# A change to a kernel

A Trainium2 kernel in raw Bass. Each change is traced through the code before it is run; then its result is given, and at the end why.

## The inputs

The reference program's inputs, by name, type and shape:

~~~text
x: float32 [1354, 256]
adj: float32 [1354, 1354]
L0_gnn_W: float32 [256, 256]
L0_gnn_b: float32 [256]
L0_ffn_and_w1: float32 [160, 160]
L0_ffn_and_b1: float32 [160]
L0_ffn_and_w2: float32 [160, 160]
L0_ffn_and_b2: float32 [160]
L0_ffn_or_w1: float32 [160, 160]
L0_ffn_or_b1: float32 [160]
L0_ffn_or_w2: float32 [160, 160]
L0_ffn_or_b2: float32 [160]
L0_ffn_xor_w1: float32 [160, 160]
L0_ffn_xor_b1: float32 [160]
L0_ffn_xor_w2: float32 [160, 160]
L0_ffn_xor_b2: float32 [160]
L1_gnn_weight: float32 [256, 256]
L1_gnn_bias: float32 [256]
L1_gnn_node_w: float32 [256, 1]
L1_gnn_edge_w: float32 [256, 256]
L1_ffn_Wr: float32 [256, 8]
L1_ffn_br: float32 [8]
L1_ffn_W1: float32 [8, 256, 1024]
L1_ffn_b1: float32 [8, 1024]
L1_ffn_W2: float32 [8, 1024, 256]
L1_ffn_b2: float32 [8, 256]
L2_gnn_W: float32 [512, 256]
L2_gnn_a_w: float32 [256]
L2_gnn_a_b: float32 []
L2_gnn_fc_w: float32 [256, 256]
L2_gnn_fc_b: float32 [256]
L2_ffn_Wg: float32 [256, 8]
L2_ffn_Wgu: float32 [8, 256, 1024]
L2_ffn_bgu: float32 [8, 1024]
L2_ffn_Wd: float32 [8, 512, 256]
L2_ffn_bd: float32 [8, 256]
L3_gnn_W_stack: float32 [2, 256, 512]
L3_ffn_ln_scale: float32 [256]
L3_ffn_ln_bias: float32 [256]
L3_ffn_shared_in_w: float32 [1024, 256]
L3_ffn_shared_out_w: float32 [256, 512]
L3_ffn_shared_out_b: float32 [256]
L3_ffn_expert_in_w: float32 [1024, 256]
L3_ffn_expert_out_weight: float32 [8, 256, 512]
L3_ffn_expert_out_bias: float32 [8, 256]
L3_ffn_group_gate_w: float32 [2, 256]
L3_ffn_expert_gate_w: float32 [8, 256]
L3_ffn_group_bias: float32 [2]
L3_ffn_expert_bias: float32 [8]
~~~

## The kernel

This version passes the check below. Parts that the changes do not touch are left out, as marked.

~~~python
from contextlib import ExitStack
import concourse.bass as bass
from concourse import mybir
F32, F32R, BF16 = mybir.dt.float32, mybir.dt.float32r, mybir.dt.bfloat16
I32, U32 = mybir.dt.int32, mybir.dt.uint32
ALU = mybir.AluOpType
ACT = mybir.ActivationFunctionType
AX = mybir.AxisListType
P = 128
N = 1354
D = 256
KD = D // P
TILES = -(-N // P)
# ... lines 14 to 16 left out
CHUNKS = [(a, min(BANK, N - a)) for a in range(0, N, BANK)]
PCHUNKS = [(a, min(BANK, NP - a)) for a in range(0, NP, BANK)]
# ... lines 19 to 27 left out
NPROB, NADJ, NPT, RING = 3, 3, 3, 4
GE = 160
STAGES = ("L0_gnn", "L0_ffn", "L1_gnn", "L1_ffn", "L2_gnn", "L2_ffn", "L3_gnn", "L3_ffn")
def build(nc, d, out, stages=STAGES):
    with ExitStack() as ctx:
        def sem(name):
            return ctx.enter_context(nc.semaphore(name))
        base = (nc.sbuf_base + 31) // 32 * 32
        top = nc.sbuf_usable_end
        class Area:
            def __init__(self, at):
                self.at = at
            def __call__(self, name, shape, dt=F32):
# ... lines 41 to 43 left out
                t = nc.alloc_sbuf_tensor_at(name, list(shape), dt, offset=self.at)
                self.at += (words * (2 if dt == BF16 else 4) + 31) // 32 * 32
                assert self.at <= top, (name, self.at, top)
                return t
        keep = Area(base)
        resid = keep("resid", [P, TILES, D])
        normed_at = keep.at
        normed = keep("normed", [P, TILES, D])
# ... lines 52 to 88 left out
        nib_w = keep("nib_w", [64, 2 * GE + 2])
# ... lines 90 to 102 left out
        shared_at = keep.at
# ... lines 104 to 107 left out
        w_hi = g0("w_hi", [P, KD, 2 * D + 2], F32R)
        w_lo = g0("w_lo", [P, KD, 2 * D + 2], F32R)
        ATTENTION_BYTES = 4 * (TILES * D * 2 + KD * NP * 2 + NPROB * NP + NADJ * N + 2 * NPT * BANK + N + 4 * D) + 512
        g = Area((top - ATTENTION_BYTES) // 32 * 32)
        attention_at = g.at
        made = Area(attention_at)
        before = made("before", [P, P])
        values_hi = g("values_hi", [P, TILES, D], F32R)
        values_lo = g("values_lo", [P, TILES, D], F32R)
        q_hi = g("q_hi", [P, KD, NP], F32R)
        q_lo = g("q_lo", [P, KD, NP], F32R)
        probs = g("probs", [P, NPROB, NP])
        adj_rows = g("adj_rows", [P, NADJ, N])
        pt_hi = g("pt_hi", [P, NPT, BANK], F32R)
        pt_lo = g("pt_lo", [P, NPT, BANK], F32R)
        mask_bias = g("mask_bias", [P, 2, N], BF16)
        bias_row = g("bias_row", [P, D])
        biased = g("biased", [P, 3, D])
        k_at = (attention_at - 4 * (3 * N + D + 3 * KD * D + 2 * KD * P) - 512) // 32 * 32
        keys_at = attention_at - 4 * 2 * KD * NP
        g1 = Area(keys_at)
        k_hi = g1("k_hi", [P, KD, NP], F32R)
        k_lo = g1("k_lo", [P, KD, NP], F32R)
        g2 = Area(k_at)
        unscaled = g2("unscaled", [P, TILES, D])
        deg_part = g2("deg_part", [P, TILES, 12])
        g3 = Area(k_at)
        s2_row = g3("s2_row", [P, N])
        a_row = g3("a_row", [P, D])
        a_prod = g3("a_prod", [P, 2, KD, D], BF16)
        attn_w = g3("attn_w", [P, 2, KD])
        attn_raw = g3("attn_raw", [P, 2, KD, D])
        rep_hi = g3("rep_hi", [P, KD, P], F32R)
        rep_lo = g3("rep_lo", [P, KD, P], F32R)
        s1 = g3("s1", [P, TILES])
        s1_fifth = g3("s1_fifth", [P, TILES])
        ab = g3("ab", [P, 1])
        leaky = g3("leaky", [P, 2, N])
        assert g0.at <= min(k_at, keys_at) and max(g1.at, g2.at, g3.at) <= attention_at
        n = Area(shared_at)
        bit_w = n("bit_w", [P, TILES, 64])
        bits = n("bits", [P, TILES, 64])
        nib_max = n("nib_max", [P, TILES, 4])
        nib_rev = n("nib_rev", [P, TILES, 4])
        nib = n("nib", [P, TILES, 4])
        opf = n("opf", [P, TILES, 3])
        opn = n("opn", [P, TILES, 2])
        sel = n("sel", [P, TILES, 3])
        active = n("active", [P, TILES, 3])
# ... lines 157 to 165 stand in the diff
        m = Area(shared_at)
        expert_w = m("expert_w", [P, E * 4096])
        logits_t = Area(m.at)("logits_t", [E, NP])
        bias12 = m("bias12", [12, E, 2, P], BF16)
        bias3 = m("bias3", [3, E, D], BF16)
        block_of = m("block_of", [12, 4, P], BF16)
        block_of_f = m("block_of_f", [12, 4, P])
        assert m.at >= shared_at + 4 * E * 4096 + 4 * NP
        m_at = m.at
        mturned_hi = m("mturned_hi", [P, KD, NP], F32R)
        mturned_lo = m("mturned_lo", [P, KD, NP], F32R)
        m2 = Area(m_at)
        slot_x = m2("slot_x", [P, 2, D])
        slot_xt = m2("slot_xt", [P, 2, KD, P])
        slot_ht = m2("slot_ht", [P, 2, 1024])
        slot_y = m2("slot_y", [P, 2, D])
        slot_w = [m2("slot_w0", [P, KD, 1024]), Area(normed_at)("slot_w1", [P, KD, 1024])]
        slot_silu = Area(shared_at + 4 * E * 3072)("slot_silu", [P, BANK])
        m5 = Area(m_at + 4 * 4 * D)
        place_hot = m5("place_hot", [P, 2 * TILES, P], BF16)
        slot_hot = m5("slot_hot", [P, 2 * TILES, SLOTS], BF16)
        slot_vals = m5("slot_vals", [P, 2 * TILES, 2, SLOTS], BF16)
        m3 = Area(max(m.at, m2.at, m5.at))
        router_raw = m3("router_raw", [P, KD, E])
        router_hi = m3("router_hi", [P, KD, E], F32R)
        router_lo = m3("router_lo", [P, KD, E], F32R)
        router_b = m3("router_b", [P, E])
        split_f = m3("split_f", [80, 3, P])
        split_b = m3("split_b", [80, 3, P], BF16)
        m4 = Area(shared_at)
        gathered = m4("gathered", [P, TILES, 2, D])
        f = Area(shared_at)
        nat_in = f("nat_in", [P, 2, 8, D])
        nat_out = f("nat_out", [P, E + 1, KD, BANK])
        assert f.at <= keys_at, (f.at, keys_at)
        f1 = Area(shared_at)
        act_silu = f1("act_silu", [P, 2, BANK])
        act_h = f1("act_h", [P, 2, BANK])
        act_t_hi = f1("act_t_hi", [P, 2, BANK], F32R)
        act_t_lo = f1("act_t_lo", [P, 2, BANK], F32R)
        f_turned_hi = f1("f_turned_hi", [P, KD, NP], F32R)
        f_turned_lo = f1("f_turned_lo", [P, KD, NP], F32R)
        f.at = max(f.at, f1.at)
        in_hi = f("in_hi", [P, 2, KD, 1024], F32R)
        in_lo = f("in_lo", [P, 2, KD, 1024], F32R)
        out_hi = f("out_hi", [P, 4, 9 * D], F32R)
        out_lo = f("out_lo", [P, 4, 9 * D], F32R)
        gate_nat = f("gate_nat", [E + 2, D])
        gate_hi = f("gate_hi", [P, KD, E + 2], F32R)
# ... lines 215 to 224 left out
        f_logits_t = Area(f.at)("f_logits_t", [E + 2, NP])
        cnt_t = f("cnt_t", [E + 1, TILES, P])
        bias9 = f("bias9", [E + 1, D])
        psum = ctx.enter_context(nc.psum_tensor("psum", [P, 8, BANK], F32))
# ... lines 229 to 241 left out
        rows_normed = sem("rows_normed")
        block = ctx.enter_context(nc.Block())
        counts = {"v": 0, "s": 0, "p": 0, "norms": 0}
        def vstep(v, ins):
            counts["v"] += 1
            ins.then_inc(vector_step, 1)
            v.wait_ge(vector_step, counts["v"])
# ... lines 249 to 310 left out
                biased_ready=TILES + (x == "L2_gnn") if x in ("L0_gnn", "L2_gnn") else 0, leaky_used=TILES if x == "L2_gnn" else 0)
        gb = {}
        so_far, adj_so_far = {name: 0 for name in graph_counts("L0_gnn")}, [0] * NADJ
        for x in graph_layers:
            gb[x] = dict(adj_loaded=list(adj_so_far), **so_far)
            so_far = {name: so_far[name] + n_ for name, n_ in graph_counts(x).items()}
            adj_so_far = [adj_so_far[i] + 16 * len(range(i, TILES, NADJ)) for i in range(NADJ)]
        ml = {}
        for x in moe_layers:
            class sems:
                w_loaded = sem(f"{x}_w_loaded")
                r_loaded = sem(f"{x}_r_loaded")
                b_loaded = sem(f"{x}_b_loaded")
                b_split = sem(f"{x}_b_split")
                b_placed = sem(f"{x}_b_placed")
                b_spread = sem(f"{x}_b_spread")
                item_ready = sem(f"{x}_item_ready")
                item_hi = sem(f"{x}_item_hi")
                item_done = sem(f"{x}_item_done")
                logits = sem(f"{x}_logits")
                gap = sem(f"{x}_gap")
                gap_exp = sem(f"{x}_gap_exp")
                chosen = sem(f"{x}_chosen")
                counted = sem(f"{x}_counted")
                placed = sem(f"{x}_placed")
                rows_stored = sem(f"{x}_rows_stored")
                hot_ready = sem(f"{x}_hot_ready")
                mapped = sem(f"{x}_mapped")
                sources_ready = sem(f"{x}_sources_ready")
                x_loaded = [sem(f"{x}_x_loaded{i}") for i in range(2)]
                x_turned = sem(f"{x}_x_turned")
                w_kept_s = sem(f"{x}_w_kept_s")
                w_kept_v = sem(f"{x}_w_kept_v")
                xt_ready = sem(f"{x}_xt_ready")
                h_ready = sem(f"{x}_h_ready")
                h_kept_s = sem(f"{x}_h_kept_s")
                h_kept_v = sem(f"{x}_h_kept_v")
                y_ready = sem(f"{x}_y_ready")
                y_kept = sem(f"{x}_y_kept")
                y_stored = [sem(f"{x}_y_stored{i}") for i in range(2)]
            ml[x] = sems
        if moe_layers:
            y_loaded = [sem(f"y_loaded{i}") for i in range(NG)]
        class ns:
            w_zeroed = sem("nib_w_zeroed")
            w_loaded = sem("nib_w_loaded")
            feats_ready = sem("nib_feats_ready")
            turned = sem("nib_turned")
            turned_kept = sem("nib_turned_kept")
            hidden = sem("nib_hidden")
# ... lines 361 to 366 stand in the diff
            out_loaded = sem("f_out_loaded")
            item_ready = sem("f_item_ready")
            item_hi = sem("f_item_hi")
            item_done = sem("f_item_done")
            rows_ready = sem("f_rows_ready")
            exp_in = sem("f_exp_in")
            exp_out = sem("f_exp_out")
            cnt_ready = sem("f_cnt_ready")
            cnt_turned = sem("f_cnt_turned")
            cnt_kept = sem("f_cnt_kept")
            h_ready = sem("f_h_ready")
            silu = sem("f_silu")
            h_kept = sem("f_h_kept")
            h_turned = sem("f_h_turned")
            ht_hi = sem("f_ht_hi")
            ht_done = sem("f_ht_done")
            ht_used = sem("f_ht_used")
            y_ready = sem("f_y_ready")
            y_used = sem("f_y_used")
        def pairs(hi, lo):
            return lambda *ix: (hi[ix], lo[ix])
        def product(eng, o, lhs, rhs, start, stop):
            eng.matmul(o, lhs[0], rhs[0], start=start, stop=False)
            eng.matmul(o, lhs[0], rhs[1], start=False, stop=False)
            return eng.matmul(o, lhs[1], rhs[0], start=False, stop=stop)
        def row_stats(v, t):
            v.bn_stats(stats[:, t, :], resid[:, t, :])
        def norm_vector(v, src, index):
            vstep(v, v.engine_nop())
            for t in range(TILES):
                ins = v.bn_aggr(mean_var[:, t, :], stats[:, t, :])
            vstep(v, ins)
            v.tensor_scalar(var_eps[:], mean_var[:, :, 1], EPS, None, ALU.add).then_inc(var_ready, 1)
            v.wait_ge(std_ready, index + 1)
            vstep(v, v.reciprocal(rstd[:], std[:]))
            for t in range(TILES):
                v.tensor_scalar(normed[:, t, :], src[:, t, :], mean_var[:, t, 0:1], rstd[:, t:t + 1],
                                ALU.subtract, ALU.mult).then_inc(rows_normed, 1)
        def norm_scalar(a, index):
            a.wait_ge(var_ready, index + 1)
            a.activation(std[:], var_eps[:], ACT.Sqrt).then_inc(std_ready, 1)
        def ring_free(eng, done, k, start=0):
            if k >= RING:
                eng.wait_ge(done, start + k - RING + 1)
        def turn_tensor(pe, i, k, wait_rows):
            for j in range(min(2, TILES - i)):
                pe.wait_ge(rows_normed, wait_rows + i + j + 1)
                for kb in range(KD):
                    ins = pe.transpose(psum[:, k % RING, kb * 256 + j * P:kb * 256 + (j + 1) * P],
                                       normed[:, i + j, kb * P:(kb + 1) * P], ident[:])
# ... lines 417 to 424 left out
        def graph_tensor(pe, x, rows_base):
# ... lines 426 to 428 left out
            for k, it in enumerate(items):
# ... lines 430 to 432 left out
                if it[0] == "turn":
                    ins = turn_tensor(pe, it[1], k, rows_base)
# ... lines 435 to 522 left out
        def graph_scalar(a, x):
            s, b, items = gs, gb[x], graph_items(x)
            n_pe = 0
            for k, it in enumerate(items):
# ... lines 527 to 535 left out
                bank = psum[:, k % RING, :]
# ... lines 537 to 539 left out
                elif it[0] == "features":
                    _, dst, mb, c = it
                    at, width = PCHUNKS[c]
                    ins = a.copy((q_hi if dst == "q" else k_hi)[:, mb, at:at + width], bank[:, 0:width])
                elif it[0] == "values":
# ... lines 545 to 547 left out
                    else:
                        ins = a.copy(values_hi[:, it[1], :], bank[:, 0:D])
                else:
                    at, width = CHUNKS[it[1]]
                    ins = a.copy(s2_row[:, at:at + width], bank[:, 0:width])
# ... lines 553 to 586 left out
        def graph_vector(v, x):
# ... lines 588 to 603 left out
            def add_bias(t, k, nth):
                bank = psum[:, k % RING, :]
                v.wait_ge(s.w_loaded, b["w_loaded"] + 16 * w_dmas[x])
                v.wait_ge(s.item_ready, b["item_ready"] + nth)
                if x == "L2_gnn":
                    v.tensor_scalar(s1[:, t:t + 1], bank[:, D:D + 1], ab[:, 0:1], None, ALU.add)
                v.tensor_tensor(biased[:, t % 3, :], bank[:, 0:D], bias_row[:], ALU.add).then_inc(s.biased_ready, 1)
            for k, it in enumerate(items):
                bank = psum[:, k % RING, :]
# ... lines 613 to 632 left out
                elif it[0] == "features":
                    _, dst, mb, c = it
                    at, width = PCHUNKS[c]
                    h_, l_ = (q_hi, q_lo) if dst == "q" else (k_hi, k_lo)
                    ins = v.tensor_tensor(l_[:, mb, at:at + width], bank[:, 0:width],
                                          h_[:, mb, at:at + width].bitcast(F32), ALU.subtract)
                elif it[0] == "values":
                    t = it[1]
                    if x == "L1_gnn":
                        v.tensor_copy(node_logit[:, t:t + 1], bank[:, D:D + 1])
                    ins = v.tensor_tensor(values_lo[:, t, :], bank[:, 0:D], values_hi[:, t, :].bitcast(F32), ALU.subtract)
# ... lines 644 to 666 left out
            def front(r):
# ... lines 668 to 678 left out
                for c, (at, width) in enumerate(CHUNKS):
                    n_ = r * NG + c
                    v.wait_ge(s.scores_ready, b["scores_ready"] + n_ + 1)
                    bank = psum[:, n_ % RING, 0:width]
                    if masked:
                        ins = v.tensor_tensor_reduce(pr[:, at:at + width], bank, mb[:, at:at + width], 1.0, LOWEST,
                                                     ALU.add, ALU.max, chunk_max[:, r, c:c + 1])
                    else:
                        ins = v.tensor_scalar(pr[:, at:at + width], bank, 1.0, None, ALU.mult, ALU.max,
# ... lines 688 to 703 left out
            def back(r):
# ... lines 705 to 712 left out
                if x in ("L1_gnn", "L2_gnn"):
                    v.scalar_tensor_tensor(resid[:, r, :], o, row_scale[:, r:r + 1], resid[:, r, :],
                                           ALU.mult, ALU.add).then_inc(s.mixed_taken, 1)
                else:
                    ins = v.scalar_tensor_tensor(normed[:, r, :], o, row_scale[:, r:r + 1], normed[:, r, :],
# ... lines 718 to 720 left out
                    v.scalar_tensor_tensor(normed[:, r, :], normed[:, r, :], 0.01, normed[:, r, :],
                                           ALU.mult, ALU.max).then_inc(rows_normed, 1)
                    if x == "L3b":
                        v.wait_ge(rows_normed, counts["rows_end_" + x] - TILES + r + 1)
                        vstep(v, v.tensor_tensor(resid[:, r, :], resid[:, r, :], normed[:, r, :], ALU.add))
# ... lines 726 to 750 left out
            if x == "L0_gnn":
# ... lines 752 to 757 left out
                for t in range(TILES):
                    ins = v.scalar_tensor_tensor(resid[:, t, :], unscaled[:, t, :], row_scale[:, t:t + 1],
                                                 resid[:, t, :], ALU.mult, ALU.add)
# ... lines 761 to 763 left out
        def graph_pool(p, x):
# ... lines 765 to 768 left out
            if x == "L1_gnn":
# ... lines 770 to 773 left out
                for t in range(TILES):
                    ins = p.tensor_tensor(resid[:, t, :], resid[:, t, :], bias_row[:], ALU.add)
# ... lines 776 to 791 left out
        def load_weights(q, x):
            s, b = gs, gb[x]
            def put(dst, src):
                q.dma_start(dst, src).then_inc(s.w_loaded, 16)
            def rows(w):
                return w.rearrange("(k p) n -> p k n", p=P)
            def every(b):
                return b.rearrange("(o n) -> o n", o=1).to_broadcast([P, D])
            if x == "L0_gnn":
                put(w_raw[:, :, 0:D], rows(d["L0_gnn_W"]))
                put(bias_row[:], every(d["L0_gnn_b"]))
            elif x == "L1_gnn":
                put(w_raw[:, :, 0:D], rows(d["L1_gnn_edge_w"]))
                put(w_raw[:, :, D:2 * D], rows(d["L1_gnn_weight"]))
                with nc.allow_non_contiguous_dma(reason="one column of 256 numbers"):
                    put(w_raw[:, :, 2 * D:2 * D + 1], rows(d["L1_gnn_node_w"]))
                put(bias_row[:], every(d["L1_gnn_bias"]))
            elif x == "L2_gnn":
                put(w_raw[:, :, 0:D], rows(d["L2_gnn_fc_w"]))
                put(attn_raw[:], d["L2_gnn_W"].rearrange("(h k p) n -> p h k n", h=2, p=P))
                put(bias_row[:], every(d["L2_gnn_fc_b"]))
                put(a_row[:], every(d["L2_gnn_a_w"]))
                put(ab[:], d["L2_gnn_a_b"].to_broadcast([P, 1]))
            else:
                put(w_raw[:, :, 0:2 * D], rows(d["L3_gnn_W_stack"][0 if x == "L3a" else 1]))
        def load_adjacency(q, x, ahead):
            s, b = gs, gb[x]
            for r in range(TILES):
                if r >= NADJ:
                    if x == "L2_gnn":
                        q.wait_ge(s.adj_used, b["adj_used"] + r - NADJ + 1)
                    else:
                        q.wait_ge(s.probs_ready, b["probs_ready"] + r - NADJ + 1)
                rows = LAST if r == TILES - 1 else P
                q.dma_start(adj_rows[0:rows, r % NADJ, :], d["adj"][r * P:r * P + rows, :]).then_inc(
                    s.adj_loaded[r % NADJ], 16)
                if r == NADJ:
                    q.wait_ge(s.item_done, b["item_done"] + len(graph_items(x)))
                if r >= NADJ:
                    for load in ahead[(r - NADJ) * 2:(r - NADJ) * 2 + 2]:
                        load()
        def load_nibble_weights(q):
            q.wait_ge(ns.w_zeroed, 1)
            for o, op in enumerate(("and", "or", "xor")):
                w1, b1 = d[f"L0_ffn_{op}_w1"], d[f"L0_ffn_{op}_b1"]
                w2, b2 = d[f"L0_ffn_{op}_w2"], d[f"L0_ffn_{op}_b2"]
                r = 6 * o
                with nc.allow_non_contiguous_dma(reason="one column of the second layer"):
                    for dst, src in ((nib_w[r:r + 2, 0:GE], w1[0:2, :]), (nib_w[r + 2:r + 5, 0:GE], w1[44:47, :]),
                                     (nib_w[r + 5:r + 6, 0:GE], b1.rearrange("(o n) -> o n", o=1)),
                                     (nib_w[r + 5:r + 6, GE:2 * GE], w2[:, 64:65].rearrange("n o -> o n")),
                                     (nib_w[r + 5:r + 6, 2 * GE:2 * GE + 1], b2.rearrange("(o n) -> o n", o=1)[:, 64:65])):
# ... lines 844 to 856 stand in the diff
            vstep(v, v.scalar_tensor_tensor(bits[:], normed[:, :, 16:80], 0.5, bit_w[:], ALU.is_gt, ALU.mult))
            vstep(v, v.tensor_reduce(nib_max[:].rearrange("p t k -> p (t k)"),
                                     bits[:].rearrange("p t (k j) -> p (t k) j", j=16), AX.X, ALU.max))
            vstep(v, v.tensor_scalar(nib_rev[:], nib_max[:], -1.0, 16.0, ALU.mult, ALU.add))
            v.scalar_tensor_tensor(nib[:], nib_max[:], 0.0, nib_rev[:], ALU.is_gt, ALU.mult)
            vstep(v, v.tensor_scalar(opf[:], normed[:, :, 1:4], 0.5, None, ALU.is_gt))
            vstep(v, v.tensor_scalar(opn[:], opf[:, :, 0:2], -1.0, 1.0, ALU.mult, ALU.add))
            v.tensor_copy(sel[:, :, 0:1], opf[:, :, 0:1])
            v.tensor_tensor(sel[:, :, 1:2], opf[:, :, 1:2], opn[:, :, 0:1], ALU.mult)
            v.tensor_tensor(sel[:, :, 2:3], opn[:, :, 0:1], opn[:, :, 1:2], ALU.mult)
            vstep(v, v.tensor_tensor(active[:, :, 0:1], opf[:, :, 0:1], opf[:, :, 1:2], ALU.max))
            vstep(v, v.tensor_tensor(active[:, :, 1:2], active[:, :, 0:1], opf[:, :, 2:3], ALU.max))
            vstep(v, v.scalar_tensor_tensor(active[:, :, 2:3], normed[:, :, 0:1], 0.5, active[:, :, 1:2],
                                            ALU.is_ge, ALU.mult))
            vstep(v, v.tensor_scalar(active[:, :, 0:1], active[:, :, 2:3], 2.0, None, ALU.mult))
            for row in range(2):
                v.tensor_copy(feat6[:, row, :, 0:1], nib[:, :, row:row + 1])
                v.tensor_copy(feat6[:, row, :, 1:2], nib[:, :, 2 + row:3 + row])
                v.tensor_copy(feat6[:, row, :, 2:4], normed[:, :, 2:4])
                v.tensor_copy(feat6[:, row, :, 4:5], normed[:, :, 1:2])
                ins = v.memset(feat6[:, row, :, 5:6], 1.0)
            vstep(v, ins)
            for row in range(2):
                for o in range(3):
                    at = 32 * row + 6 * o
# ... lines 882 to 903 stand in the diff
        def nibble_scalar(a):
            for c, (t0, w_) in enumerate(GROUPS):
# ... lines 906 to 916 stand in the diff
                for j in range(w_):
# ... lines 918 to 931 stand in the diff
        up_w = expert_w[:, 0:E * UP].rearrange("p (e k n) -> p e k n", e=E, k=KD)
        down = {x: expert_w[:, E * UP:E * (UP + kh * D)].rearrange("p (e k n) -> p e k n", e=E, k=kh)
                for x, kh in (("L1_ffn", 8), ("L2_ffn", 4))}
        y_loads = [32, 32, 64]
        def logit_items():
            turns = [("turn", i) for i in range(0, TILES, 2)]
            return (turns[0:3] + [("chunk", 0)] + turns[3:5] + [("chunk", 1)] + turns[5:] + [("chunk", 2), ("logits",)])
        def moe_items():
            return [("weights",)] + logit_items()
        def logits_tensor(pe, it, items, k, width, turned, w, logits_t, done):
            if it[0] == "chunk":
                a_, cols = PCHUNKS[it[1]]
                pe.wait_ge(done, items.index(("turn", min(4 * it[1] + 2, (TILES - 1) // 2 * 2))) + 1)
                for kb in range(KD):
                    ins = product(pe, psum[0:width, k % RING, 0:cols], w(slice(None), kb, slice(None)),
                                  turned(slice(None), kb, slice(a_, a_ + cols)), kb == 0, kb == KD - 1)
            else:
                pe.wait_ge(done, k)
                for t in range(TILES):
                    ins = pe.transpose(psum[:, k % RING, t * width:(t + 1) * width], logits_t[:, t * P:(t + 1) * P],
                                       ident[0:width, 0:width])
            return ins
        def load_router(q, x):
            s = ml[x]
            q.dma_start(router_raw[:], d[MOE[x][4]].rearrange("(k p) e -> p k e", p=P)).then_inc(s.r_loaded, 16)
            if x == "L1_ffn":
                q.dma_start(router_b[:], d["L1_ffn_br"].rearrange("(o n) -> o n", o=1).to_broadcast([P, E])).then_inc(
                    s.r_loaded, 16)
            q.dma_start(split_f[0:64, 0, :], d[MOE[x][1]].rearrange("e (j n) -> (e j) n", n=P)).then_inc(s.b_loaded, 16)
            q.dma_start(split_f[64:80, 0, :], d[MOE[x][3]].rearrange("e (j n) -> (e j) n", n=P)).then_inc(s.b_loaded, 16)
        def load_up(q, x, e):
            q.dma_start(up_w[:, e], d[MOE[x][0]][e].rearrange("(k p) n -> p k n", p=P)).then_inc(ml[x].w_loaded, 16)
        def load_down(q, x, e):
            q.dma_start(down[x][:, e], d[MOE[x][2]][e].rearrange("(k p) n -> p k n", p=P)).then_inc(ml[x].w_loaded, 16)
        up_ahead = {"L1_ffn": min(E, (attention_at - shared_at) // (4 * UP)) if "L1_gnn" in stages else 0,
                    "L2_ffn": min(E, (k_at - shared_at) // (4 * UP)) if "L2_gnn" in stages else 0}
        def place_biases(q, x):
            s = ml[x]
            q.wait_ge(s.b_split, 1)
            for i in range(3):
                q.dma_start(bias_scratch[i], split_b[:, i, :]).then_inc(s.b_placed, 16)
            q.wait_ge(s.b_placed, 48)
            q.wait_ge(s.logits, 1)
            blocks = bias_scratch[:, 0:E * 8, :].rearrange("i (e b) n -> i e b n", b=4)
            for b in range(4):
                q.dma_start(bias12[3 * b:3 * b + 3].rearrange("i e c n -> i (e c) n"), blocks[:, :, b, :]).then_inc(
                    s.b_spread, 16)
            q.dma_start(bias3[:].rearrange("i e (b n) -> i (e b) n", n=P), bias_scratch[:, E * 8:E * 10, :]).then_inc(
                s.b_spread, 16)
        def store_rows(q, x, rows_base):
            q.wait_ge(rows_normed, rows_base + TILES)
            q.dma_start(x_rows.rearrange("(t p) n -> p t n", p=P), normed[:]).then_inc(ml[x].rows_stored, 16)
# ... lines 984 to 995 left out
        def moe_tensor(pe, x, rows_base):
            s = ml[x]
            turned, w = pairs(mturned_hi, mturned_lo), pairs(router_hi, router_lo)
            for k, it in enumerate(moe_items()):
# ... lines 1000 to 1002 left out
                if it[0] == "turn":
                    ins = turn_tensor(pe, it[1], k, rows_base)
# ... lines 1005 to 1011 left out
            for t in range(TILES - 1):
                rest = TILES - 1 - t
                pe.matmul(psum[:, 4, (t + 1) * E:TILES * E].rearrange("p (t e) -> p t e", e=E), ones_b[:],
                          both[:, t:t + 1, :].to_broadcast([P, rest, E]), start=False, stop=t == TILES - 2)
# ... lines 1016 to 1034 left out
            def up(k, parity, early=False):
# ... lines 1036 to 1042 left out
                for c in range(2):
                    pe.matmul(psum[:, 2 * parity + c, :], one(bias12[:, e, c, :]),
                              block_of[:].rearrange("p b n -> p (b n)"), start=True, stop=False)
                    for b in range(4):
                        o = psum[:, 2 * parity + c, b * P:(b + 1) * P]
                        at = (4 * c + b) * P
                        for kb in range(KD):
                            ins = pe.matmul(o, slot_w[parity][:, kb, at:at + P], slot_xt[:, parity, kb, :],
# ... lines 1051 to 1081 left out
        def moe_scalar(a, x):
# ... lines 1083 to 1111 left out
            def keep_h(k, parity, early=False):
                a.wait_ge(s.h_ready, k * 2 + 1)
                if x == "L1_ffn":
                    if not early:
                        a.wait_ge(s.y_ready, k - 1)
                    a.activation(slot_ht[:, parity, 0:BANK], psum[:, 2 * parity, :], ACT.Relu).then_inc(s.h_kept_s, 1)
# ... lines 1118 to 1142 left out
        def moe_vector(v, x, inst):
# ... lines 1144 to 1165 left out
            def rows(ap, width=E):
                return ap.to_broadcast([P, TILES, width])
            v.wait_ge(s.item_ready, len(moe_items()) - 1)
            src = psum[:, (len(moe_items()) - 1) % RING, 0:TILES * E].rearrange("p (t e) -> p t e", e=E)
            ins = v.tensor_tensor(logits[:], src, router_b[:].rearrange("p (o e) -> p o e", o=1)
                                  .to_broadcast([P, TILES, E]), ALU.add)
# ... lines 1172 to 1191 left out
            vstep(v, v.tensor_tensor(step_gt[:], per_expert[:, 0, :].rearrange("p (e o) -> p e o", o=1)
                                     .to_broadcast([P, E, TILES]), steps128[:], ALU.is_gt))
            vstep(v, v.tensor_reduce(per_expert[:, 1, :], step_gt[:], AX.X, ALU.add))
            vstep(v, v.tensor_tensor(lt_prod[:], expert_lt[:], per_expert[:, 1:2, :].to_broadcast([P, E, E]), ALU.mult))
            vstep(v, v.tensor_reduce(per_expert[:, 2, :], lt_prod[:], AX.X, ALU.add))
            vstep(v, v.tensor_tensor(per_expert[:, 3, :], per_expert[:, 2, :], per_expert[:, 1, :], ALU.add))
            vstep(v, v.tensor_tensor(slot_ge[:], slot_iota[:], per_expert[:, 3:4, :].to_broadcast([P, SLOTS, E]),
# ... lines 1199 to 1201 left out
            vstep(v, v.scalar_tensor_tensor(rest[:], per_expert[:, 2:3, :].to_broadcast([P, TILES, E]), float(P),
# ... lines 1203 to 1211 left out
            def each(ap, width):
                return ap.rearrange("p w (t o) -> p (w t) o", o=1).to_broadcast([P, 2 * TILES, width])
            def const(ap, width):
                return ap[:].rearrange("p (o j) -> p o j", o=1).to_broadcast([P, 2 * TILES, width])
# ... lines 1216 to 1236 left out
            def keep_h(k, parity, early=False):
# ... lines 1238 to 1240 left out
                bank = psum[:, 2 * parity + 1, :]
                if x == "L1_ffn":
                    v.tensor_scalar(slot_ht[:, parity, BANK:2 * BANK], bank, 0.0, None, ALU.max).then_inc(s.h_kept_v, 1)
                else:
                    v.wait_ge(s.h_kept_s, k + 1)
                    v.tensor_tensor(slot_ht[:, parity, 0:BANK], bank, slot_silu[:], ALU.mult).then_inc(s.h_kept_v, 1)
# ... lines 1247 to 1270 left out
            for c, (t0, w_) in enumerate(GROUPS):
                v.wait_ge(y_loaded[c], y_loads[c] * (inst + 1))
                for which in range(2):
                    for t in range(t0, t0 + w_):
                        r_ = LAST if t == TILES - 1 else P
                        ins = v.scalar_tensor_tensor(resid[0:r_, t, :], gathered[0:r_, t, which, :],
                                                     gate[0:r_, t, which:which + 1], resid[0:r_, t, :],
# ... lines 1278 to 1314 left out
        def load_f(q):
            def every(b, width):
                return b.rearrange("(o n) -> o n", o=1).to_broadcast([P, width])
# ... lines 1318 to 1331 left out
        def f_source(it, k):
            bank = psum[:, k % RING, :]
            if it[0] == "gates":
                return bank[:, 0:KD * (E + 2)].rearrange("p (k n) -> p k n", k=KD), gate_hi[:], gate_lo[:]
            if it[0] == "in":
                _, wh, kb, half = it
                cols = slice(half * BANK, (half + 1) * BANK)
                return bank, in_hi[:, wh, kb, cols], in_lo[:, wh, kb, cols]
            if it[0] == "out":
                _, e, kp = it
                ix = (slice(None), slice(2 * kp, 2 * kp + 2), slice(e * D, (e + 1) * D))
                return bank.rearrange("p (k n) -> p k n", k=2), out_hi[ix], out_lo[ix]
            src, cols = turn_source(it[1], k)
            return src, f_turned_hi[:, :, cols], f_turned_lo[:, :, cols]
        def f_tensor(pe, rows_base):
            s = fs
            for k, it in enumerate(f_items()):
# ... lines 1349 to 1360 left out
                elif it[0] == "out":
                    _, e, kp = it
                    pe.wait_ge(s.out_loaded, 16 * (E + 1))
                    for j in range(2):
                        for nb in range(2):
                            at = (2 * kp + j) * P
                            ins = pe.transpose(psum[:, k % RING, j * D + nb * P:j * D + (nb + 1) * P],
                                               nat_out[:, e, nb, at:at + P], ident[:])
                elif it[0] == "turn":
                    ins = turn_tensor(pe, it[1], k, rows_base)
# ... lines 1371 to 1472 left out
        def f_norm(v, rows_base, index):
            v.wait_ge(rows_normed, rows_base + TILES)
            for t in range(TILES):
                ins = v.bn_stats(stats[:, t, :], normed[:, t, :])
# ... lines 1477 to 1483 left out
            for t in range(TILES):
                v.tensor_scalar(normed[:, t, :], normed[:, t, :], mean_var[:, t, 0:1], rstd[:, t:t + 1],
                                ALU.subtract, ALU.mult).then_inc(fs.rows_ready, 1)
        def f_scale(p):
            p.wait_ge(fs.loaded, 16 * 8)
            for t in range(TILES):
                p.wait_ge(fs.rows_ready, t + 1)
                pstep(p, p.tensor_tensor(normed[:, t, :], normed[:, t, :], ln_rows[:, 0, :], ALU.mult))
                p.tensor_tensor(normed[:, t, :], normed[:, t, :], ln_rows[:, 1, :], ALU.add).then_inc(rows_normed, 1)
        probs4, hot1, rest4, hot2 = esel[:, 2], esel[:, 3], esel[:, 4], esel[:, 5]
        def four(ap):
            return ap.to_broadcast([P, TILES, 4])
# ... lines 1496 to 1532 left out
        def f_vector(v):
            s = fs
            f_norm(v, rows_at["L3_ffn"], norm_index["L3_ffn"] + 1)
# ... lines 1536 to 1543 left out
            bank = psum[:, (len(f_items()) - 1) % RING, 0:TILES * (E + 2)].rearrange("p (t e) -> p t e", t=TILES)
            ins = v.tensor_tensor(glog[:], bank, gate_b[:].rearrange("p (o e) -> p o e", o=1)
                                  .to_broadcast([P, TILES, E + 2]), ALU.add)
# ... lines 1547 to 1563 left out
            for t in range(TILES):
# ... lines 1565 to 1573 left out
                ins = v.tensor_tensor(resid[:, t, :], psum[:, 5, 0:D], resid[:, t, :], ALU.add)
                ins.then_inc(s.y_used, 1)
                v.wait_ge(s.y_used, 5 * t + 1)
                for q in range(4):
                    v.wait_ge(s.y_ready, 5 * t + 2 + q)
                    for j in range(2):
                        ins = v.scalar_tensor_tensor(resid[:, t, :], psum[:, 6 + q % 2, j * D:(j + 1) * D],
                                                     comb[:, t, 2 * q + j:2 * q + j + 1], resid[:, t, :],
# ... lines 1582 to 1587 left out
        rows_at = {}
        count = 1
        rows = 0
        for st in stages:
            if st == "L3_gnn":
                numbers["L3a"], numbers["L3b"] = count, count + 1
                rows_at["L3a"], rows_at["L3b"] = rows, rows + TILES
                rows += 3 * TILES
                count += 2
            else:
                numbers[st] = count
                rows_at[st] = rows
                rows += TILES * (2 if st == "L3_ffn" else 1)
                count += 1
        counts["rows_end_L3b"] = rows_at.get("L3b", 0) + 2 * TILES
# ... lines 1603 to 1617 left out
        def _(sp):
            for c, (t0, w_) in enumerate(GROUPS):
                w_ = min(w_, TILES - 1 - t0)
                sp.dma_start(resid[:, t0:t0 + w_, :],
                             d["x"][t0 * P:(t0 + w_) * P, :].rearrange("(t p) n -> p t n", p=P)).then_inc(x_loaded[c], 16)
            sp.wait_ge(padding_zeroed, 1)
            sp.dma_start(resid[0:LAST, TILES - 1, :], d["x"][(TILES - 1) * P:N, :]).then_inc(x_loaded[NG - 1], 16)
            for x in order:
# ... lines 1626 to 1634 left out
                elif x in ml:
                    load_router(sp, x)
                    store_rows(sp, x, rows_at[x])
# ... lines 1638 to 1640 left out
                        load_down(sp, x, e)
                    load_results(sp, x)
                elif x == "L3_ffn":
                    load_f(sp)
                    if "L3_gnn" not in stages:
                        for wh in range(2):
                            load_f_in(sp, wh)
                        for e in range(E + 1):
                            load_f_out(sp, e)
            sp.wait_ge(stage_done, 4 * (count - 1))
            sp.dma_start(out[0:(TILES - 1) * P, :].rearrange("(t p) n -> p t n", p=P),
                         resid[:, 0:TILES - 1, :]).then_inc(out_stored, 16)
            sp.dma_start(out[(TILES - 1) * P:N, :], resid[0:LAST, TILES - 1, :]).then_inc(out_stored, 16)
            sp.wait_ge(out_stored, 32)
        @block.gpsimd
        def _(p):
            p.memset(resid[:, TILES - 1, :], 0.0).then_inc(padding_zeroed, 1)
            p.memset(ident[:], 0.0)
            p.memset(valid[:], 1.0)
            p.memset(ones3[:], 1.0)
            p.memset(ones_b[:], 1.0)
            p.memset(before[:], 1.0)
            pstep(p, p.memset(ones[:], 1.0))
            p.affine_select(out=ident[:], in_=ident[:], compare_op=ALU.not_equal, fill=1.0, base=0,
                            pattern=[[-1, P]], channel_multiplier=1)
            p.affine_select(out=before[:], in_=before[:], compare_op=ALU.is_gt, fill=0.0, base=0,
                            pattern=[[1, P]], channel_multiplier=-1)
            pstep(p, p.affine_select(out=valid[:], in_=valid[:], compare_op=ALU.is_gt, fill=0.0, base=N,
                                     pattern=[[-P, TILES]], channel_multiplier=-1))
            p.tensor_copy(before_b[:], before[:])
            p.memset(nib_w[:], 0.0).then_inc(ns.w_zeroed, 1)
            for choice in range(2):
                p.iota(tile_p[:, 0, choice, :], pattern=[[1, TILES]], base=1 + choice * TILES, channel_multiplier=0,
                       allow_small_or_imprecise_dtypes=True)
                pstep(p, p.iota(tile_p[:, 1, choice, :], pattern=[[0, TILES]], base=0, channel_multiplier=1,
                                allow_small_or_imprecise_dtypes=True))
                for c in range(2):
                    p.tensor_tensor(tile_p[:, c, choice, :], tile_p[:, c, choice, :], valid[:], ALU.mult)
            p.iota(place_row[:], pattern=[[1, P]], base=0, channel_multiplier=0, allow_small_or_imprecise_dtypes=True)
            p.iota(place_slot[:], pattern=[[1, SLOTS]], base=0, channel_multiplier=0, allow_small_or_imprecise_dtypes=True)
            p.iota(spare_row[:], pattern=[[P, SLOTS]], base=2 * NP + P, channel_multiplier=1,
                   allow_small_or_imprecise_dtypes=True)
            for dst, pattern, start in ((rank_down[:], [[0, TILES], [-1, E]], E), (steps128[:], [[0, E], [P, TILES]], 0),
                                        (slot_iota[:], [[1, SLOTS], [0, E]], 0)):
                p.iota(dst, pattern=pattern, base=start, channel_multiplier=0, allow_small_or_imprecise_dtypes=True)
            pstep(p, p.memset(expert_lt[:], 1.0))
            p.affine_select(out=expert_lt[:], in_=expert_lt[:], compare_op=ALU.is_gt, fill=0.0, base=0,
                            pattern=[[1, E], [-1, E]], channel_multiplier=0)
            p.tensor_scalar(invalid_bias[:], valid[:], -1.0, 1e30, ALU.add, ALU.mult).then_inc(consts_ready, 1)
            for x in order:
# ... lines 1691 to 1697 stand in the diff
                    f_scale(p)
                stage_end(p, numbers[x])
        @block.scalar
        def _(a):
            a.wait_ge(consts_ready, 1)
            for x in order:
                if x != "L3b":
                    norm_scalar(a, norm_index[x])
                if x in gb:
                    graph_scalar(a, x)
                elif x == "L0_ffn":
                    nibble_scalar(a)
                elif x in ml:
                    moe_scalar(a, x)
                elif x == "L3_ffn":
                    f_scalar(a)
                stage_end(a, numbers[x])
        @block.vector
        def _(v):
            v.wait_ge(consts_ready, 1)
            for c, (t0, w_) in enumerate(GROUPS):
                v.wait_ge(x_loaded[c], 32 if c == NG - 1 else 16)
                for t in range(t0, t0 + w_):
                    row_stats(v, t)
            for x in order:
                if x != "L3b":
                    norm_vector(v, resid, norm_index[x])
                if x in gb:
                    graph_vector(v, x)
                elif x == "L0_ffn":
                    nibble_vector(v, rows_at[x])
                elif x in ml:
                    moe_vector(v, x, moe_layers.index(x))
                elif x == "L3_ffn":
                    f_vector(v)
                stage_end(v, numbers[x])
        @block.tensor
        def _(pe):
            pe.wait_ge(consts_ready, 1)
            for x in order:
                if x in gb:
                    graph_tensor(pe, x, rows_at[x])
                elif x == "L0_ffn":
                    nibble_tensor(pe)
                elif x in ml:
                    moe_tensor(pe, x, rows_at[x])
                elif x == "L3_ffn":
                    f_tensor(pe, rows_at[x] + TILES)
                stage_end(pe, numbers[x])
# ... lines 1747 to 1771 left out
~~~

## The check

Each version is built for the chip and then run in the instruction-level simulator with its race detector on. The run must end, and the outputs must be finite and agree with the reference within bounds. A version can fail by a data race, a semaphore race, a deadlock, NaN or inf, wrong values, a read of memory that it has not written, or a refusal by the build. The simulator fills memory that was never written with NaN and refuses most reads of bytes that still belong to an earlier tile. The race detector takes semaphore waits and drains, with what follows from them, as order. Queue order serves between TensorE's matmuls and transposes, except in the row-tile case below; on another engine it does not order a compute instruction's write after an earlier compute instruction's read, whatever the distance. It also counts as data races, when nothing orders them, two engines on one PSUM bank and 32-partition quadrant, reads included; two matmuls from different row tiles of one tiling mode into one bank and quadrant; and two Pool instructions in which different Q7 cores both read or both write the same 16 partitions, the cores being counted from each operand's start partition. A wait on an engine's compute instruction covers its earlier compute instructions. Most reads of SBUF or PSUM bytes last written under another tensor's name are refused, padding included.

## Change 1, to the kernel above

~~~diff
--- before.py
+++ after.py
@@ -157,9 +157,9 @@
         feat6 = n("feat6", [P, 2, TILES, 6])
         feats = n("feats", [P, TILES, 64])
         feats_t = n("feats_t", [64, TILES, P])
-        hidden = n("hidden", [P, 2, GE])
-        nib_prod = n("nib_prod", [P, 2, GE])
-        res_b = n("res_b", [P, TILES, 2])
+        hidden = n("hidden", [P, 2, 2, GE])
+        nib_prod = n("nib_prod", [P, 2, 2, GE])
+        res_b = n("res_b", [P, TILES, 1])
         res = n("res", [P, TILES, 2])
         digit = n("digit", [P, 2 * TILES, 16])
         onehot = n("onehot", [P, 2 * TILES, 16])
@@ -361,6 +361,7 @@
             relu = sem("nib_relu")
             used = sem("nib_used")
             iota = sem("nib_iota")
+            added = sem("nib_added")
         class fs:
             loaded = sem("f_loaded")
             in_loaded = [sem(f"f_in_loaded{i}") for i in range(2)]
@@ -844,13 +845,15 @@
                         q.dma_start(dst, src).then_inc(ns.w_loaded, 16)
             q.wait_ge(ns.w_loaded, 16 * 15)
             q.dma_start(nib_w[32:50, :], nib_w[0:18, :]).then_inc(ns.w_loaded, 16)
-        NIB_BANKS = 4
-        def nibble_pool(p):
+        NIB_BANKS = 2
+        def nibble_pool(p, rows_base):
             p.iota(bit_w[:].rearrange("p t (k j) -> p t k j", j=16), pattern=[[0, TILES], [0, 4], [-1, 16]], base=16,
                    channel_multiplier=0, allow_small_or_imprecise_dtypes=True)
             p.iota(digit[:], pattern=[[0, 2 * TILES], [1, 16]], base=0, channel_multiplier=0,
                    allow_small_or_imprecise_dtypes=True)
             p.memset(feats[:], 0.0).then_inc(ns.iota, 1)
+            p.wait_ge(rows_normed, rows_base + TILES)
+            p.tensor_tensor(resid[:], resid[:], normed[:], ALU.add).then_inc(ns.added, 1)
         def nibble_vector(v, rows_base):
             v.wait_ge(ns.iota, 1)
             v.wait_ge(rows_normed, rows_base + TILES)
@@ -882,22 +885,22 @@
                     ins = v.tensor_tensor(feats[:, :, at:at + 6], feat6[:, row, :, :],
                                           sel[:, :, o:o + 1].to_broadcast([P, TILES, 6]), ALU.mult)
             ins.then_inc(ns.feats_ready, 1)
-            for k in range(2 * TILES):
-                t, row = k // 2, k % 2
-                bank = psum[:, 4 + k % NIB_BANKS, :]
-                v.wait_ge(ns.relu, k + 1)
-                v.tensor_tensor_reduce(nib_prod[:, k % 2, :], hidden[:, k % 2, :], bank[:, GE:2 * GE], 1.0, 0.0,
-                                       ALU.mult, ALU.add, res[:, t, row:row + 1])
-                v.tensor_copy(res_b[:, t, row:row + 1], bank[:, 2 * GE:2 * GE + 1]).then_inc(ns.used, 1)
-            v.wait_ge(ns.used, 2 * TILES)
-            vstep(v, v.tensor_tensor(res[:], res[:], res_b[:], ALU.add))
+            for t in range(TILES):
+                bank = psum[:, 4 + t % NIB_BANKS, :]
+                v.wait_ge(ns.relu, t + 1)
+                for row in range(2):
+                    v.tensor_tensor_reduce(nib_prod[:, t % 2, row, :], hidden[:, t % 2, row, :], bank[:, GE:2 * GE], 1.0, 0.0,
+                                           ALU.mult, ALU.add, res[:, t, row:row + 1])
+                v.tensor_copy(res_b[:, t, :], bank[:, 2 * GE:2 * GE + 1]).then_inc(ns.used, 1)
+            v.wait_ge(ns.used, TILES)
+            vstep(v, v.tensor_tensor(res[:], res[:], res_b[:].to_broadcast([P, TILES, 2]), ALU.add))
             vstep(v, v.tensor_scalar(res[:], res[:], 0.0, 15.0, ALU.max, ALU.min))
             vstep(v, v.tensor_scalar(res[:], res[:], ROUND, ROUND, ALU.add, ALU.subtract))
             vstep(v, v.tensor_tensor(onehot[:], digit[:], res[:].rearrange("p t (r o) -> p (t r) o", o=1)
                                      .to_broadcast([P, 2 * TILES, 16]), ALU.is_equal))
             both = onehot[:].rearrange("p (t r) j -> p t (r j)", r=2)
             vstep(v, v.tensor_tensor(both, both, active[:, :, 0:1].to_broadcast([P, TILES, 32]), ALU.mult))
-            vstep(v, v.tensor_tensor(resid[:], resid[:], normed[:], ALU.add))
+            v.wait_ge(ns.added, 1)
             vstep(v, v.tensor_tensor(resid[:, :, 80:112], resid[:, :, 80:112], both, ALU.add))
             for t in range(TILES):
                 row_stats(v, t)
@@ -906,11 +909,13 @@
                 a.wait_ge(ns.turned, c + 1)
                 a.copy(feats_t[:, t0:t0 + w_, :], psum[0:64, c, 0:w_ * P].rearrange("p (t n) -> p t n", n=P)).then_inc(
                     ns.turned_kept, 1)
-            for k in range(2 * TILES):
-                a.wait_ge(ns.hidden, k + 1)
-                if k >= 2:
-                    a.wait_ge(ns.used, k - 1)
-                a.activation(hidden[:, k % 2, :], psum[:, 4 + k % NIB_BANKS, 0:GE], ACT.Relu).then_inc(ns.relu, 1)
+            for t in range(TILES):
+                a.wait_ge(ns.hidden, t + 1)
+                if t >= 2:
+                    a.wait_ge(ns.used, t - 1)
+                a.activation(hidden[:, t % 2, 0, :], psum[:, 4 + t % NIB_BANKS, 0:GE], ACT.Relu)
+                a.activation(hidden[:, t % 2, 1, :], psum[:, 6 + t % NIB_BANKS, 0:GE],
+                             ACT.Relu).then_inc(ns.relu, 1)
         def nibble_tensor(pe):
             pe.wait_ge(ns.feats_ready, 1)
             for c, (t0, w_) in enumerate(GROUPS):
@@ -918,14 +923,13 @@
                     ins = pe.transpose(psum[0:64, c, j * P:(j + 1) * P], feats[:, t0 + j, :], ident[:])
                 ins.then_inc(ns.turned, 1)
             pe.wait_ge(ns.w_loaded, 16 * 16)
-            for k in range(2 * TILES):
-                t, row = k // 2, k % 2
+            for t in range(TILES):
                 pe.wait_ge(ns.turned_kept, t // 4 + 1)
-                if k >= NIB_BANKS:
-                    pe.wait_ge(ns.used, k - NIB_BANKS + 1)
-                at = 32 * row
-                pe.matmul(psum[:, 4 + k % NIB_BANKS, 0:2 * GE + 1], feats_t[at:at + 18, t, :],
-                          nib_w[at:at + 18, 0:2 * GE + 1], start=True, stop=True).then_inc(ns.hidden, 1)
+                if t >= NIB_BANKS:
+                    pe.wait_ge(ns.used, t - NIB_BANKS + 1)
+                pe.matmul(psum[:, 4 + t % NIB_BANKS, 0:2 * GE + 1], feats_t[0:18, t, :], nib_w[0:18, 0:2 * GE + 1], start=True, stop=True)
+                pe.matmul(psum[:, 6 + t % NIB_BANKS, 0:GE], feats_t[32:50, t, :], nib_w[32:50, 0:GE],
+                          start=True, stop=True).then_inc(ns.hidden, 1)
         MOE = {"L1_ffn": ("L1_ffn_W1", "L1_ffn_b1", "L1_ffn_W2", "L1_ffn_b2", "L1_ffn_Wr"),
                "L2_ffn": ("L2_ffn_Wgu", "L2_ffn_bgu", "L2_ffn_Wd", "L2_ffn_bd", "L2_ffn_Wg")}
         UP = KD * 1024
@@ -1691,7 +1695,7 @@
                 if x in gb:
                     graph_pool(p, x)
                 elif x == "L0_ffn":
-                    nibble_pool(p)
+                    nibble_pool(p, rows_at[x])
                 elif x in ml:
                     moe_pool(p, x)
                 elif x == "L3_ffn":
~~~

### Trace

1. The diff, hunk by hunk.
   - Buffers: `hidden` and `nib_prod` become `[P, 2, 2, GE]`; `res_b` becomes `[P, TILES, 1]`.
   - New semaphore `added`.
   - `NIB_BANKS` goes from 4 to 2; `nibble_pool` takes `rows_base`, waits on `rows_normed` and adds `normed` into `resid`, then increments `added`.
   - `nibble_vector`: the loop runs over 11 tiles, two reductions and one `res_b` copy each. `res_b` is broadcast, and the residual add becomes a wait on `added`.
   - `nibble_scalar`: two Relu per tile, from banks 4/5 and 6/7, with one `relu` increment.
   - `nibble_tensor`: two matmuls per tile, the second only GE columns wide, one `hidden` increment.
   - The Pool call site passes `rows_at[x]`.

2. Space. Tiles number 11 (1354 = 10·128 + 74). `hidden` and `nib_prod` each grow from 1280 to 2560 bytes; `res_b` shrinks from 96 to 64 padded. The net is +2528 bytes. The printed area `n` totals 23872 bytes from `shared_at`. `expert_w` alone runs tens of kilobytes from the same `shared_at`. Does `n` now reach data live in this stage? `attention_at` is `top` − 100512, rounded down, and `k_at` lies about 25976 bytes below it. The m areas need over 160 KB above `shared_at` if E is 8, which leaves at least roughly 40 KB from `shared_at` to `k_at`. The definition of E is left out; nothing printed is reached.

3. Values. Row 1 now uses row 0's `bank[:, GE:2 * GE]` and column 2·GE. Are those the same for both rows? `nib_w[r + 5]` alone holds w2 and b2 in columns GE to 2·GE; rows r to r+4 of those columns are zero from `p.memset(nib_w[:], 0.0)`. The feature at index 5 is `v.memset(feat6[:, row, :, 5:6], 1.0)` for either row, multiplied by `sel[:, :, o:o + 1]`, which has no row index. The weights at 32:50 are a copy of 0:18. So the product is the selected w2 and b2, identical for both rows. The result is unchanged.

4. TensorE, per tile: row 0 goes to `4 + t % 2`, row 1 to `6 + t % 2`. t=0: banks 4 and 6; t=1: 5 and 7; t=2: 4 and 6 after `used >= 1`; t=10: 4 and 6 after `used >= 9`. The operands start at partitions 0 and 32, so these are different row tiles, which the Trainium skill forbids in one bank and quadrant at once. Banks 4 and 5 take only row tile 0, banks 6 and 7 only row tile 32. No bank is shared. Each output is at most 321 columns, below 512, and the second is fully written over the 160 columns read.

5. Does `hidden` on the second matmul cover the first, in another row tile? The Trainium skill's TensorE page states that matmuls start and end in program order, concurrent row tiles included, and calls one increment on the last sound. The check also counts a wait on an engine's compute instruction as covering its earlier compute instructions. `a.wait_ge(ns.hidden, t + 1)` therefore covers both.

6. ScalarE and VectorE on the banks. t=0: ScalarE reads 4 and 6, then increments `relu` on the second Relu. VectorE waits `relu >= 1`, which covers the first Relu also, and reads bank 4 only. Can ScalarE be on bank 4 at the same time? At t=1 it is on 5 and 7; at t=2 it waits `used >= 1`, set by the final `tensor_copy` of tile 0, after both reductions. At t=10 it waits `used >= 9`, tile 8 finished. No two engines share a bank.

7. TensorE overwriting banks 6 and 7, which VectorE never reads: does `used` prove that ScalarE has read them? `used` for tile t−2 follows `relu >= t-1`, and that increment is on the Relu that read bank 6 or 7. The chain closes for t=2 (`used >= 1`) through t=10 (`used >= 9`).

8. `hidden[:, t % 2]` is written again at t+2 after `used >= t+1`, meaning both reductions of t are done. `nib_prod[:, t % 2, row]` is rewritten at t+2 by VectorE after `relu >= t+3`, and that Relu waited for `used >= t+1`; the writes are ordered. Within a tile the two rows are disjoint. Each reduction has one PSUM input and one SBUF input, which the PSUM page allows.

9. Totals: `hidden`, `relu` and `used` each reach 11. `v.wait_ge(ns.used, TILES)` requires 11, so every `res` and `res_b` write is complete before the add. The broadcast from `[P, 11, 1]` to `[P, 11, 2]` takes the form of `active[:, :, 0:1].to_broadcast`. No element is unwritten: `res_b[:, t, :]` is copied for every t.

10. Pool add. Legality: fp32 SBUF operands on GpSimd, no PSUM. Is `resid` free? `rows_at["L0_ffn"]` is 11, so the wait is `rows_normed >= 22`. The last increment is on the VectorE instruction that read the last `resid` tile and wrote `normed`; it follows the statistics reads of `resid`, so the wait covers them. Only VectorE adds counts 12 to 22 in this stage. Pool cannot be early.

11. Who touches `resid` or `normed` while Pool works? VectorE reads `normed` for `bits`, `opf`, `active` and `feat6`, reads beside reads. No printed instruction between there and `v.wait_ge(ns.added, 1)` writes `normed` or touches `resid`. ScalarE and TensorE work on `feats_t`, PSUM and `hidden`. After `added`, VectorE adds columns 80:112 and runs `row_stats`. Both the Pool write and its `normed` read precede that wait, so a later rewrite of `normed` on VectorE is ordered also.

12. Pool's neighbours: `iota`, `iota`, `memset` write other buffers, all operands at start partition 0, so each core keeps its 16 partitions. `ns.iota` is incremented before the new wait, and VectorE needs nothing from Pool before `rows_normed` reaches 22; no cycle forms. `ns.added` has one increment and one wait, so no semaphore race. The body of `stage_end` is left out; VectorE's own wait carries the `resid` order regardless.

13. Arithmetic order is preserved: `resid + normed` first, then the one-hot addition. Removing the VectorE add removes one `vstep`, and the count is kept inside `vstep`, so later waits follow.

14. Weighing: no fault was found on the printed lines. The riskiest new access is Pool's in-place write of all of `resid`, closed ahead by `p.wait_ge(rows_normed, rows_base + TILES)` and behind by `v.wait_ge(ns.added, 1)`. The residual doubt is an unseen layout or stage line. The forecast is a pass.

Verdict before the run: it passes the check (chance of passing: 88 in 100).

### Result

The version passed the check.

## Why change 1 passed

A near version failed with a data race:

~~~text
RaceCondition: Single-core race (core 0)
WRITE(nib_prod_149) without proper synchronization with prior op WRITE(nib_prod_149) which is DVE instruction #201, but this WRITE is only synchronized with DVE instructions through #200.
Prior Instruction I-3157 : DVE TENSOR_TENSOR_REDUCE wait:S[nib_relu]>=1 out=[dt.float32@nib_prod_149_set:[[320, 128], [1, 160]], dt.float32@res_151_set:[[22, 128], [1, 1]]] in=[dt.float32@hidden_148_set:[[640, 128], [1, 160]], dt.float32@psum_set+2208:[[4096, 128], [1, 160]], 0, 1] isa_opcode=174 verify=True op_name=TENSOR_TENSOR_REDUCE rd1_en=True subdim=0 shape=CustomDveShape.TTSS imm2=0.0 row=1 perf_max=0 stateful=False 
[cut]
~~~

From that version to this one:

~~~diff
--- before.py
+++ after.py
@@ -159,5 +159,5 @@
         feats_t = n("feats_t", [64, TILES, P])
         hidden = n("hidden", [P, 2, 2, GE])
-        nib_prod = n("nib_prod", [P, 2, GE])
+        nib_prod = n("nib_prod", [P, 2, 2, GE])
         res_b = n("res_b", [P, TILES, 1])
         res = n("res", [P, TILES, 2])
@@ -890,5 +890,5 @@
                 v.wait_ge(ns.relu, t + 1)
                 for row in range(2):
-                    v.tensor_tensor_reduce(nib_prod[:, row, :], hidden[:, t % 2, row, :], bank[:, GE:2 * GE], 1.0, 0.0,
+                    v.tensor_tensor_reduce(nib_prod[:, t % 2, row, :], hidden[:, t % 2, row, :], bank[:, GE:2 * GE], 1.0, 0.0,
                                            ALU.mult, ALU.add, res[:, t, row:row + 1])
                 v.tensor_copy(res_b[:, t, :], bank[:, 2 * GE:2 * GE + 1]).then_inc(ns.used, 1)
~~~

The easiest place to break is the unused product `nib_prod`. Two VectorE reductions write it for every tile, and only the last instruction of the tile, the `res_b` copy, carries `.then_inc(ns.used, 1)`.

This version indexes it `nib_prod[:, t % 2, row, :]`, so a slot is written again two tiles later. The write of tile t+2 follows `v.wait_ge(ns.relu, t + 1)`, which is `relu >= t+3` there. The Relu giving that count ran after `a.wait_ge(ns.used, t - 1)`, which is `used >= t+1` there. The copy of tile t is then complete, and its reductions with it. For tile 2 this means `relu >= 3` after `used >= 1`.

The near version wrote `nib_prod[:, row, :]`, so tile 1 reused the slots of tile 0. At t = 1 ScalarE does not wait on `used` at all (`if t >= 2`), so `relu >= 2` proves nothing about the reductions of tile 0. The message names the earlier write as the reduction waiting on `S[nib_relu]>=1` with input at `psum_set+2208`, which is bank 4, column 160: tile 0. Its output `nib_prod_149_set` carries no offset, so it is row 0. The later write is likely tile 1, row 0; it is not printed. The rule that VectorE queue order does not order these two writes comes from the message.

The trace in hindsight. Step 8 decided it: it follows the reuse of `nib_prod` through `relu >= t+3` back to `used >= t+1`. The near version has the same waits, but they do not cover its reuse of a slot one tile later. Step 2 rested partly on a left-out line (E), and step 12 left `stage_end` unseen. The pass settles, for the simulator, the doubts about layout and about Pool's in-place add to `resid`; the order behind `rows_normed >= 22` and `ns.added` held there. It settles nothing about the chip.

To carry over. When a loop is regrouped so that one semaphore increment covers several VectorE writes, check that each scratch slot's reuse distance still matches the distance at which the other engine's wait proves the earlier write done, even for a scratch output that no printed line reads.
